# Rescheduling of the post-attention pipeline, split expert-input loads, zero fill moved to the sync queue, and engine warm-up

A Trainium2 kernel in raw Bass, reviewed for correctness before it was run.

## The reference

~~~python
import numpy as np
import jax
import jax.numpy as jnp
def _softmax(x, axis=-1):
    return jax.nn.softmax(x, axis=axis)
def _gelu(x):
    return jax.nn.gelu(x, approximate=True)
def _silu(x):
    return jax.nn.silu(x)
def _sigmoid(x):
    return jax.nn.sigmoid(x)
def _layernorm(x, axis=-1, eps=1e-05):
    m = jnp.mean(x, axis=axis, keepdims=True)
    v = jnp.var(x, axis=axis, keepdims=True)
    return (x - m) / jnp.sqrt(v + eps)
def _scatter_add(tgt, idx, src, axis=0):
    return tgt.at[idx].add(src)
def _segment_sum(src, seg, n):
    return jax.ops.segment_sum(src, seg, n)
kernel_name = 'mk_decoder_preln_d1_seqx_r8_658dee'
def setup_inputs(seed: int=0):
    np.random.seed(seed)
    _w = jnp.asarray
    def _rec_inputs():
        import jax
        import jax.numpy as jnp
        _rk = jax.random.key(seed)
        x = -0.000125 + 0.9999 * jax.random.normal(jax.random.fold_in(_rk, 1), (2, 512, 128), jnp.float32)
        _lenS = 512 - jax.random.randint(jax.random.fold_in(_rk, 7), (2,), 0, max(1, 512 // 4) + 1, jnp.int32)
        _lenS2 = 32 - jax.random.randint(jax.random.fold_in(_rk, 8), (2,), 0, max(1, 32 // 4) + 1, jnp.int32)
        _ctx_768P = jax.random.normal(jax.random.fold_in(_rk, 11), (2, 16, 96), jnp.float32)
        _ctx_768c = jax.random.dirichlet(jax.random.fold_in(_rk, 511), 0.3 * jnp.ones((16,), jnp.float32), (2, 32))
        _ctx_768t = jnp.einsum('bsk,bkd->bsd', _ctx_768c, _ctx_768P)
        _ctx_768t = _ctx_768t * jax.lax.rsqrt(jnp.mean(jnp.square(_ctx_768t)) + 1e-12) * 0.953939
        ctx_768 = 0.00272024 + 0.999456 * (_ctx_768t + 0.3 * jax.random.normal(jax.random.fold_in(_rk, 611), (2, 32, 96), jnp.float32))
        return (x, ctx_768)
    x, ctx_768 = _rec_inputs()
    def _L0_attn_setup():
        import jax, jax.numpy as jnp
        import numpy as np
        N_HEAD = 16
        NEG_BIG = 10000000000.0
        key = jax.random.key(seed)
        k1, k2, k3 = jax.random.split(key, 3)
        B, T, D = (2, 256, 128)
        x = jax.random.normal(k1, (B, T, D), dtype=jnp.float32)
        W_attn = jax.random.normal(k2, (D, 3 * D), dtype=jnp.float32) * 0.02
        b_attn = jnp.zeros((3 * D,), dtype=jnp.float32)
        W_proj = jax.random.normal(k3, (D, D), dtype=jnp.float32) * 0.02
        b_proj = jnp.zeros((D,), dtype=jnp.float32)
        return {'x': x, 'W_attn': W_attn, 'b_attn': b_attn, 'W_proj': W_proj, 'b_proj': b_proj}
    _L0_attn_all = _L0_attn_setup()
    _L0_attn_in = {k: v for k, v in _L0_attn_all.items() if k in ('W_attn', 'b_attn', 'W_proj', 'b_proj')}
    del _L0_attn_all
    def _L0_xattn_setup():
        import jax, jax.numpy as jnp
        import numpy as np
        B, N, M = (8, 512, 77)
        Q_DIM, CTX_DIM = (128, 96)
        H, D = (16, 64)
        INNER = H * D
        key = jax.random.key(seed)
        ks = jax.random.split(key, 7)
        x = jax.random.normal(ks[0], (B, N, Q_DIM), dtype=jnp.float32)
        context = jax.random.normal(ks[1], (B, M, CTX_DIM), dtype=jnp.float32)
        Wq = jax.random.normal(ks[2], (Q_DIM, INNER), dtype=jnp.float32) * Q_DIM ** (-0.5)
        Wk = jax.random.normal(ks[3], (CTX_DIM, INNER), dtype=jnp.float32) * CTX_DIM ** (-0.5)
        Wv = jax.random.normal(ks[4], (CTX_DIM, INNER), dtype=jnp.float32) * CTX_DIM ** (-0.5)
        Wo = jax.random.normal(ks[5], (INNER, Q_DIM), dtype=jnp.float32) * INNER ** (-0.5)
        bo = jax.random.normal(ks[6], (Q_DIM,), dtype=jnp.float32) * 0.01
        return {'x': x, 'context': context, 'Wq': Wq, 'Wk': Wk, 'Wv': Wv, 'Wo': Wo, 'bo': bo}
    _L0_xattn_all = _L0_xattn_setup()
    _L0_xattn_in = {k: v for k, v in _L0_xattn_all.items() if k in ('Wq', 'Wk', 'Wv', 'Wo', 'bo')}
    del _L0_xattn_all
    def _L0_ffn_setup():
        import jax, jax.numpy as jnp
        import numpy as np
        S, B, H, I, E = (64, 2, 128, 352, 8)
        key = jax.random.key(seed)
        ks = jax.random.split(key, 5)
        return {'hidden_states': jax.random.normal(ks[0], (S, B, H), dtype=jnp.float32), 'router_w': jax.random.normal(ks[1], (E, H), dtype=jnp.float32) * 0.02, 'gate_w': jax.random.normal(ks[2], (E, I, H), dtype=jnp.float32) * 0.02, 'up_w': jax.random.normal(ks[3], (E, I, H), dtype=jnp.float32) * 0.02, 'down_w': jax.random.normal(ks[4], (E, H, I), dtype=jnp.float32) * 0.02}
    _L0_ffn_all = _L0_ffn_setup()
    _L0_ffn_in = {k: v for k, v in _L0_ffn_all.items() if k in ('router_w', 'gate_w', 'up_w', 'down_w')}
    del _L0_ffn_all
    return {'x': x, 'ctx_768': ctx_768, 'L0_attn_W_attn': _L0_attn_in['W_attn'], 'L0_attn_b_attn': _L0_attn_in['b_attn'], 'L0_attn_W_proj': _L0_attn_in['W_proj'], 'L0_attn_b_proj': _L0_attn_in['b_proj'], 'L0_xattn_Wq': _L0_xattn_in['Wq'], 'L0_xattn_Wk': _L0_xattn_in['Wk'], 'L0_xattn_Wv': _L0_xattn_in['Wv'], 'L0_xattn_Wo': _L0_xattn_in['Wo'], 'L0_xattn_bo': _L0_xattn_in['bo'], 'L0_ffn_router_w': _L0_ffn_in['router_w'], 'L0_ffn_gate_w': _L0_ffn_in['gate_w'], 'L0_ffn_up_w': _L0_ffn_in['up_w'], 'L0_ffn_down_w': _L0_ffn_in['down_w']}
def reference(x, ctx_768, L0_attn_W_attn, L0_attn_b_attn, L0_attn_W_proj, L0_attn_b_proj, L0_xattn_Wq, L0_xattn_Wk, L0_xattn_Wv, L0_xattn_Wo, L0_xattn_bo, L0_ffn_router_w, L0_ffn_gate_w, L0_ffn_up_w, L0_ffn_down_w):
    import jax
    import jax.numpy as jnp
    def _L0_attn_ref(x, W_attn, b_attn, W_proj, b_proj):
        import jax, jax.numpy as jnp
        import numpy as np
        N_HEAD = 16
        NEG_BIG = 10000000000.0
        B, T, D = x.shape
        H = N_HEAD
        dh = D // H
        qkv = x @ W_attn + b_attn
        q, k, v = jnp.split(qkv, 3, axis=-1)
        q = q.reshape(B, T, H, dh).transpose(0, 2, 1, 3)
        k = k.reshape(B, T, H, dh).transpose(0, 2, 1, 3)
        v = v.reshape(B, T, H, dh).transpose(0, 2, 1, 3)
        w = jnp.einsum('bhqd,bhkd->bhqk', q, k)
        w = w / jnp.sqrt(jnp.float32(dh))
        bias = jnp.tril(jnp.ones((T, T), dtype=w.dtype))
        w = w * bias - NEG_BIG * (1.0 - bias)
        w = jax.nn.softmax(w, axis=-1)
        a = jnp.einsum('bhqk,bhkd->bhqd', w, v)
        a = a.transpose(0, 2, 1, 3).reshape(B, T, D)
        return a @ W_proj + b_proj
    def _L0_xattn_ref(x, context, Wq, Wk, Wv, Wo, bo):
        import jax, jax.numpy as jnp
        import numpy as np
        B, N, M = (8, 512, 77)
        Q_DIM, CTX_DIM = (128, 96)
        H, D = (16, 64)
        INNER = H * D
        scale = D ** (-0.5)
        def heads(t):
            b, s, _ = t.shape
            return t.reshape(b, s, H, D).transpose(0, 2, 1, 3)
        q = heads(x @ Wq)
        k = heads(context @ Wk)
        v = heads(context @ Wv)
        scores = jnp.einsum('bhid,bhjd->bhij', q, k) * scale
        attn = jax.nn.softmax(scores, axis=-1)
        out = jnp.einsum('bhij,bhjd->bhid', attn, v)
        out = out.transpose(0, 2, 1, 3).reshape(x.shape[0], x.shape[1], INNER)
        return out @ Wo + bo
    def _L0_ffn_ref(hidden_states, router_w, gate_w, up_w, down_w):
        import jax, jax.numpy as jnp
        import numpy as np
        S, B, H, I, E = (64, 2, 128, 352, 8)
        router_logits = jnp.einsum('sbh,eh->sbe', hidden_states, router_w)
        routing_indices = jnp.argmax(router_logits, axis=-1)
        out = jnp.zeros_like(hidden_states)
        for e in range(E):
            mask = (routing_indices == e)[..., None]
            xe = jnp.where(mask, hidden_states, 0.0)
            g = jnp.einsum('sbh,ih->sbi', xe, gate_w[e])
            u = jnp.einsum('sbh,ih->sbi', xe, up_w[e])
            ye = jnp.einsum('sbi,hi->sbh', jax.nn.silu(g) * u, down_w[e])
            out = out + jnp.where(mask, ye, 0.0)
        return out
    x = x + _L0_attn_ref(_layernorm(x, axis=-1), L0_attn_W_attn, L0_attn_b_attn, L0_attn_W_proj, L0_attn_b_proj)
    x = x + _L0_xattn_ref(_layernorm(x, axis=-1), ctx_768, L0_xattn_Wq, L0_xattn_Wk, L0_xattn_Wv, L0_xattn_Wo, L0_xattn_bo)
    x = x + _L0_ffn_ref(_layernorm(x, axis=-1), L0_ffn_router_w, L0_ffn_gate_w, L0_ffn_up_w, L0_ffn_down_w)
    return x
_drawn_inputs = setup_inputs
def setup_inputs(seed=0):
    import zlib
    import numpy as np
    out = dict(_drawn_inputs(seed))
    spreads = {'L0_attn_b_attn': (0.0, 0.425), 'L0_attn_b_proj': (0.0, 0.1)}
    factors = {'L0_attn_W_attn': 8.0,
     'L0_attn_W_proj': 3.21,
     'L0_xattn_bo': 6.196,
     'L0_ffn_router_w': 7.184,
     'L0_ffn_gate_w': 6.902,
     'L0_ffn_up_w': 6.842,
     'L0_ffn_down_w': 6.835}
    for name, (base, spread) in spreads.items():
        noise = np.random.default_rng([zlib.crc32(name.encode()), seed]).standard_normal(out[name].shape)
        drawn = base * np.exp(spread * noise) if base else spread * noise
        out[name] = jnp.asarray(drawn.astype(out[name].dtype))
    for name, factor in factors.items():
        out[name] = (out[name] * factor).astype(out[name].dtype)
    return out
~~~

## The kernel before

This version passed the check below.

Parts that the change does not touch are left out, as marked.

~~~python
from contextlib import ExitStack
import concourse.bass as bass
from concourse import mybir
F32 = mybir.dt.float32
BF16 = mybir.dt.bfloat16
I32 = mybir.dt.int32
ALU = mybir.AluOpType
ACT = mybir.ActivationFunctionType
AX = mybir.AxisListType
P = 128
B, T, D = 2, 512, 128
QT = T // P
NT = B * QT
H, DH = 16, 8
GH = 4
NG = B * H // GH
GPB = H // GH
SC = 9 * DH
MP = 2
SA = SC + MP
VW = 32
CT, CW = 32, 96
XH, XD = 16, 64
XC = XH * XD // P
XS = XH * CT
E, I = 8, 352
IC = 3
IR = I - 2 * P
PW = 2 * D + 1
NS = (NT * P + E * (P - 1)) // P
YB = 4
EPS = 1e-5
UNITS = 12
KU = 2 * QT
CONST_W = 3 * P + E * NT + NS * E + E + NT
SPLIT = {"q": 0, "k": 1}
def max_units():
    units = []
    for qt in reversed(range(QT)):
        heads = {3: 1, 2: 1, 1: 2, 0: 2}[qt]
        units += [(qt, j, heads) for j in range(0, GH, heads)]
    return units
def decoder_layer(nc, x, ctx_t, w_attn, b_attn_qk, b_attn_v, w_proj, b_proj, wq_t, wk, wv, wo, bo,
                  router_t, gate_up, down, consts, out):
    units = max_units()
    assert len(units) == UNITS
    with ExitStack() as ctx:
        def sb(name, shape, dt=F32):
            return ctx.enter_context(nc.sbuf_tensor(name, shape, dt))
        def sem(name):
            return ctx.enter_context(nc.semaphore(name))
        q_parts_dram = nc.dram_tensor("q_parts_dram", (B, H, 3, DH, T), BF16, kind="Internal").ap()
        k_parts_dram = nc.dram_tensor("k_parts_dram", (B, H, 5, DH, T), BF16, kind="Internal").ap()
        routed_dram = nc.dram_tensor("routed_dram", (NS * P, PW), F32, kind="Internal").ap()
# ... lines 55 to 137 left out
        slot_f = sb("slot_f", [P, NT])
        slot = sb("slot", [P, NT], I32)
        past = sb("past", [P, NS, E])
        tile_expert_f = sb("tile_expert_f", [P, 2, NS])
        tile_expert = sb("tile_expert", [P, 2, NS], I32)
        empty_row = sb("empty_row", [P, PW])
        routed_t = sb("routed_t", [P, 2, P])
        act_gate = sb("act_gate", [P, 2, I])
        hidden = sb("hidden", [P, 2, I])
        ps = ctx.enter_context(nc.psum_tensor("ps", [P, 8, T], F32))
        names = """x0_in x1_in ln1_sums w_attn_in bias_in const_in ctx_in wkv_in wqo_in proj_in xbias_in router_in experts_in
            const_ready ones_ready dve_chain act_chain pool_chain pe_chain
            ln1_stats rstd1 xn_ready xn_tr xn_t_ready qk_mm qk_read v_mm v_ready
            full_ready hi_ready rest_ready mid_ready low_ready parts_out0 parts_out1 stack0_first stack0_in stack1_first stack1_in ones_in
            kt_mm kt_read vt_mm vt_read kv_blk_zero a_mm a_read bm_mm bm_read
            unit_ready unit_read mparts_ready m_tr m_t_ready m_rows_even m_rows_odd
            st_ready exp_done masked v_copied pv_done o_copied o_tr attn_ready
            attn_tr attn_t_ready x1_mm x1_ready x1b_ready ln2_stats rstd2 xn2_ready xn2_tr xn2_t_ready
            xs_mm xs_taken xsub_ready xexp_done xinv_ready xp_ready xp_tr xp_t_ready x2_mm x2_ready
            ln3_stats rstd3 xn3_ready xn3_tr xn3_t_ready logits_mm chosen_ready counts_mm counts_read slot_ready
            experts_known zero_ready zero_out scattered routed_in routed_tr routed_t_ready
            gate_mm up_mm silu_done hidden_ready hidden_tr hidden_t_ready y_mm y_ready out_done0 out_done1 out_done2 out_done3
            tokens_ready vg_ready xb_ready""".split()
        s = {n: sem(n) for n in names}
        block = ctx.enter_context(nc.Block())
        def bank(n):
            return ps[:, n, :]
        S_BANK = (0, 1)
        ST_BANK = (2, 4)
        O_BANK = 6
        MISC = 7
        @block.sync
        def _(sp):
            sp.dma_start(x_sb[:, 0:QT, :], x[0].rearrange("(t p) d -> p t d", p=P)).then_inc(s["x0_in"], 16)
            sp.dma_start(cst[:], consts).then_inc(s["const_in"], 16)
            sp.dma_start(w_attn_sb[:], w_attn).then_inc(s["w_attn_in"], 16)
            sp.dma_start(x_sb[:, QT:NT, :], x[1].rearrange("(t p) d -> p t d", p=P)).then_inc(s["x1_in"], 16)
            sp.dma_start(ctx_sb[:], ctx_t).then_inc(s["ctx_in"], 16)
            sp.dma_start(wk_sb, wk).then_inc(s["wkv_in"], 16)
            sp.dma_start(wv_sb, wv).then_inc(s["wkv_in"], 16)
            sp.dma_start(wq_sb, wq_t.rearrange("(c p) d -> p c d", p=P)).then_inc(s["wqo_in"], 16)
            sp.dma_start(wo_sb, wo.rearrange("(c p) d -> p c d", p=P)).then_inc(s["wqo_in"], 16)
            for b in range(B):
                out_sem = s[f"parts_out{b}"]
                for p, ready in enumerate(("hi_ready", "mid_ready", "low_ready")):
                    for w, dst, places in ((0, q_parts_dram, (p,)), (1, k_parts_dram, (p, p + 3)[:2 if p < 2 else 1])):
                        sp.wait_ge(s[ready], 2 * b + w + 1)
                        for place in places:
                            sp.dma_start(dst[b, :, place], part[:, w, p, b, :]).then_inc(out_sem, 16)
                sp.wait_ge(out_sem, 16 * 8)
                for h0, h1, in_sem in ((0, GH, s[f"stack{b}_first"]), (GH, H, s[f"stack{b}_in"])):
                    for r in range(3):
                        rows, hs = slice(r * 3 * DH, (r + 1) * 3 * DH), slice(b * H + h0, b * H + h1)
                        sp.dma_start(qs[rows, hs, :],
                                     q_parts_dram[b, h0:h1].rearrange("h c d t -> (c d) h t"))\
                            .then_inc(in_sem, 16)
                        sp.dma_start(ks[rows, hs, :],
                                     k_parts_dram[b, h0:h1, r:r + 3].rearrange("h c d t -> (c d) h t"))\
                            .then_inc(in_sem, 16)
            for i in range(NG):
                sp.wait_ge(s["m_t_ready"], i + 1)
                for c in range(MP):
                    sp.dma_start(qs[SC + c:SC + c + 1, GH * i:GH * (i + 1), :],
                                 m_t[GH * c:GH * (c + 1), :]).then_inc(s["m_rows_odd" if i % 2 else "m_rows_even"], 16)
            sp.wait_ge(s["st_ready"], KU * NG)
            sp.dma_start(gate_up_sb, gate_up).then_inc(s["experts_in"], 16)
            sp.dma_start(down_sb, down).then_inc(s["experts_in"], 16)
            sp.wait_ge(s["scattered"], 16 * NT)
            for n in range(3):
                k = NS // 3
                sp.dma_start(routed[:, n * k:(n + 1) * k, :],
                             routed_dram[n * k * P:(n + 1) * k * P].rearrange("(s p) d -> p s d", p=P))\
                    .then_inc(s["routed_in"], 16)
        @block.scalar
        def _(act):
            def copy(dst, src):
                return nc.scalar.activation(dst, src, ACT.Copy)
            act.dma_start(b_qk_sb[:], b_attn_qk).then_inc(s["bias_in"], 16)
            act.dma_start(b_v_sb[:], b_attn_v.partition_broadcast(P)).then_inc(s["bias_in"], 16)
            act.dma_start(w_proj_sb[:], w_proj).then_inc(s["proj_in"], 16)
            act.dma_start(b_proj_sb[:], b_proj.partition_broadcast(P)).then_inc(s["xbias_in"], 16)
            act.dma_start(bo_sb[:], bo.partition_broadcast(P)).then_inc(s["xbias_in"], 16)
            act.dma_start(router_sb[:], router_t).then_inc(s["router_in"], 16)
            act.wait_ge(s["ones_ready"], 1)
            act.dma_start(ks[SC:SA, :, :], ones_row[:, :].unsqueeze(1).to_broadcast([MP, B * H, T]))\
                .then_inc(s["ones_in"], 16)
            act.wait_ge(s["zero_ready"], 2)
            act.dma_start(routed_dram.rearrange("(s p) d -> p s d", p=P),
                          empty_row[:, :].unsqueeze(1).to_broadcast([P, NS, PW])).then_inc(s["zero_out"], 16)
            def qk_parts(b):
                act.wait_ge(s["xn_tr"], b + 1)
                copy(xn_t[:, b, :], bank(b)).then_inc(s["xn_t_ready"], 1)
                act.wait_ge(s["bias_in"], 32)
                for w in range(2):
                    n = 2 * b + w
                    act.wait_ge(s["qk_mm"], n + 1)
                    nc.scalar.activation(full[:, w, b, :], bank(2 + w), ACT.Identity,
                                         bias=b_qk_sb[:, w:w + 1]).then_inc(s["full_ready"], 1)
# ... lines 236 to 242 left out
            for w, (mm, read, blk) in enumerate((("kt_mm", "kt_read", k_blk), ("vt_mm", "vt_read", v_blk))):
                act.wait_ge(s[mm], 1)
                for half in range(2):
                    rows = slice(64 * half, 64 * half + 64)
# ... lines 247 to 278 left out
            for i in range(NG + 1):
# ... lines 280 to 285 left out
                if i < NG:
                    for kt in range(1, QT):
                        exps(i, kt)
            def st_a(t):
                act.wait_ge(s["attn_tr"], t + 1)
                copy(tr_sb[:, 0, :], bank(0)[:, 0:P]).then_inc(s["attn_t_ready"], 1)
            def st_c(t):
                act.wait_ge(s["xn2_tr"], t + 1)
                copy(tr_sb[:, 1, :], bank(1)[:, 0:P]).then_inc(s["xn2_t_ready"], 1)
            def st_d(t):
                act.wait_ge(s["xsub_ready"], t + 1)
                nc.scalar.activation(xe[:, t % 2, :], xe[:, t % 2, :], ACT.Exp,
                                     scale=float(XD) ** -0.5).then_inc(s["xexp_done"], 1)
            def st_e(t):
                act.wait_ge(s["xp_tr"], t + 1)
                if t >= 2:
                    act.wait_ge(s["x2_mm"], t - 1)
                copy(xp_t[:, t % 2, :], bank(4)).then_inc(s["xp_t_ready"], 1)
            def st_f(t):
                act.wait_ge(s["xn3_tr"], t + 1)
                copy(tr_sb[:, 2, :], bank(0)[:, P:2 * P]).then_inc(s["xn3_t_ready"], 1)
            for step in range(NT + 4):
                for fn, lag in ((st_a, 0), (st_e, 3), (st_c, 1), (st_f, 4), (st_d, 2)):
                    if 0 <= step - lag < NT:
                        fn(step - lag)
            def mx_a(n):
                act.wait_ge(s["routed_tr"], n + 1)
                if n >= 2:
                    act.wait_ge(s["up_mm"], n - 1)
                copy(routed_t[:, n % 2, :], bank(0)[:, 0:P]).then_inc(s["routed_t_ready"], 1)
            def mx_b(n):
                act.wait_ge(s["gate_mm"], n + 1)
# ... lines 318 to 321 left out
            def mx_c(n):
                act.wait_ge(s["hidden_tr"], n + 1)
                if n >= 2:
                    act.wait_ge(s["y_mm"], n - 1)
                copy(hidden_t[:, n % 2, 0:2, :], bank(5)[:, 0:2 * P].rearrange("p (c q) -> p c q", c=2))
                copy(hidden_t[0:IR, n % 2, 2, :], bank(5)[0:IR, 2 * P:3 * P]).then_inc(s["hidden_t_ready"], 1)
            for step in range(NS + 2):
                for fn, lag in ((mx_a, 0), (mx_b, 1), (mx_c, 2)):
                    if 0 <= step - lag < NS:
                        fn(step - lag)
        @block.gpsimd
        def _(pool):
            nc.gpsimd.memset(ones_row[:], 1.0).then_inc(s["ones_ready"], 1)
            nc.gpsimd.memset(neg_half[:], -0.5).then_inc(s["pool_chain"], 1)
            nc.gpsimd.memset(empty_row[:, 0:2 * D], 0.0).then_inc(s["zero_ready"], 1)
            nc.gpsimd.memset(empty_row[:, 2 * D:PW].bitcast(I32), 2 * NT * P).then_inc(s["zero_ready"], 1)
            pool.wait_ge(s["pool_chain"], 1)
            chain = [1]
            def link(ins):
                chain[0] += 1
                ins.then_inc(s["pool_chain"], 1)
                pool.wait_ge(s["pool_chain"], chain[0])
            def inv_std(ln, lo, hi, name):
                link(nc.gpsimd.tensor_scalar(var_eps[:, ln, lo:hi], mv[:, ln, lo:hi, 1], EPS, None, ALU.add))
                nc.gpsimd.tensor_tensor(rstd[:, ln, lo:hi], var_eps[:, ln, lo:hi], neg_half[:, lo:hi], ALU.pow)\
                    .then_inc(s[name], 1)
            for b in range(B):
                pool.wait_ge(s["ln1_stats"], QT * (b + 1))
                inv_std(0, b * QT, (b + 1) * QT, "rstd1")
            link(nc.gpsimd.memset(vg[:], 0.0))
            link(nc.gpsimd.memset(vg[:, :, :, DH:DH + 1], 1.0))
            nc.gpsimd.memset(k_blk[:], 0.0).then_inc(s["kv_blk_zero"], 1)
            nc.gpsimd.memset(v_blk[:], 0.0).then_inc(s["kv_blk_zero"], 1)
            pool.wait_ge(s["x0_in"], 16)
            pool.wait_ge(s["x1_in"], 16)
            pool.wait_ge(s["xbias_in"], 32)
            nc.gpsimd.tensor_tensor(xb[:], x_sb[:], b_proj_sb[:, :].unsqueeze(1).to_broadcast([P, NT, D]), ALU.add)\
                .then_inc(s["xb_ready"], 1)
            pool.wait_ge(s["v_ready"], B)
            for i in range(NG):
                for kt in range(QT):
                    if i >= 1:
                        pool.wait_ge(s["pv_done"], QT * (i - 1) + kt + 1)
                    nc.gpsimd.tensor_copy(vg[:, kt, :, 0:DH],
                                          v_sb[:, QT * (i // GPB) + kt, GH * (i % GPB):GH * (i % GPB) + GH, :])\
                        .then_inc(s["vg_ready"], 1)
                    for pair in range(2):
                        pool.wait_ge(s["exp_done"], KU * i + 2 * kt + pair + 1)
                        blk = probs[:, kt, 2 * pair:2 * pair + 2, kt * P:(kt + 1) * P]
                        nc.gpsimd.affine_select(out=blk, in_=blk, compare_op=ALU.is_ge, fill=0.0, base=0,
                                                pattern=[[0, 2], [1, P]], channel_multiplier=-1)\
                            .then_inc(s["masked"], 1)
            def st_b(t):
                pool.wait_ge(s["ln2_stats"], t + 1)
                inv_std(1, t, t + 1, "rstd2")
                nc.gpsimd.tensor_tensor(x1b[:, t, :], x1[:, t, :], bo_sb[:], ALU.add).then_inc(s["x1b_ready"], 1)
            def st_d(t):
                pool.wait_ge(s["xinv_ready"], t + 1)
                if t >= 2:
                    pool.wait_ge(s["xp_tr"], t - 1)
                nc.gpsimd.tensor_tensor(xp[:, t % 2, :].rearrange("p (h j) -> p h j", h=XH),
                                        xe[:, t % 2, :].rearrange("p (h j) -> p h j", h=XH),
                                        xs_sum[:, t % 2, :].unsqueeze(2).to_broadcast([P, XH, CT]), ALU.mult)\
                    .then_inc(s["xp_ready"], 1)
            def st_e(t):
                pool.wait_ge(s["ln3_stats"], t + 1)
                inv_std(2, t, t + 1, "rstd3")
            for step in range(NT + 3):
                for fn, lag in ((st_b, 0), (st_d, 2), (st_e, 3)):
                    if 0 <= step - lag < NT:
                        fn(step - lag)
            pool.wait_ge(s["slot_ready"], 1)
            pool.wait_ge(s["zero_out"], 16)
            for t in range(NT):
                nc.gpsimd.indirect_dma_start(routed_dram, bass.IndirectOffsetOnAxis(ap=slot[:, t:t + 1], axis=0),
                                             row[:, t, :], None).then_inc(s["scattered"], 16)
            for n in range(NS):
                pool.wait_ge(s["y_ready"], n + 1)
                nc.gpsimd.indirect_dma_start(
                    out.rearrange("b t d -> (b t) d"),
                    bass.IndirectOffsetOnAxis(ap=routed[:, n, 2 * D:PW].bitcast(I32), axis=0),
                    y_sb[:, n % YB, :], None, bounds_check=NT * P - 1, oob_is_err=False)\
                    .then_inc(s[f"out_done{n % YB}"], 16)
            for k in range(YB):
                pool.wait_ge(s[f"out_done{k}"], 16 * len(range(k, NS, YB)))
        @block.vector
        def _(dve):
            chain = [0]
            def link(ins):
                chain[0] += 1
                ins.then_inc(s["dve_chain"], 1)
                dve.wait_ge(s["dve_chain"], chain[0])
            v = nc.vector
            def stats(ln, t, src, name):
                link(v.bn_stats(stat[:, ln, t, :], src))
                v.bn_aggr(mv[:, ln, t, :], stat[:, ln, t, :]).then_inc(s[name], 1)
            def normalise(dst, src, ln, t):
                return v.tensor_scalar(dst, src, mv[:, ln, t, 0:1], rstd[:, ln, t:t + 1], ALU.subtract, ALU.mult)
            for b in range(B):
                dve.wait_ge(s[f"x{b}_in"], 16)
                for t in range(b * QT, (b + 1) * QT):
                    v.bn_stats(stat[:, 0, t, :], x_sb[:, t, :]).then_inc(s["ln1_sums"], 1)
                for t in range(b * QT, (b + 1) * QT):
                    dve.wait_ge(s["ln1_sums"], t + 1)
                    v.bn_aggr(mv[:, 0, t, :], stat[:, 0, t, :]).then_inc(s["ln1_stats"], 1)
                if b == 0:
                    v.memset(ones_bf[:], 1.0)
                    v.memset(zeros_e[:], 0.0)
                    dve.wait_ge(s["const_in"], 16)
                    v.tensor_copy(cbf[:], cst[:, 0:3 * P]).then_inc(s["const_ready"], 1)
                    v.tensor_copy(row_token, token_number)
# ... lines 433 to 436 left out
            for b in range(B):
# ... lines 438 to 449 left out
                dve.wait_ge(s["v_mm"], b + 1)
                dve.wait_ge(s["bias_in"], 32)
                v.tensor_tensor(v_sb[:, b * QT:(b + 1) * QT, :, :].rearrange("p t h d -> p t (h d)"),
                                ps[:, 6 + b, :].rearrange("p (t n) -> p t n", t=QT),
                                b_v_sb[:, :].unsqueeze(1).to_broadcast([P, QT, D]), ALU.add)\
                    .then_inc(s["v_ready"], 1)
            def maxima(i, lo, hi):
                if lo == 0 and i >= 2:
                    dve.wait_ge(s["mparts_ready"], i - 1)
                for u in range(lo, hi):
# ... lines 460 to 462 left out
                    v.tensor_reduce(mx[:, i % 2, qt, j:j + heads],
                                    bank(S_BANK[u % 2])[:, 0:heads * w].rearrange("p (h k) -> p h k", h=heads),
                                    AX.X, ALU.max).then_inc(s["unit_read"], 1)
            def max_parts(i):
                dve.wait_ge(s["unit_read"], UNITS * (i + 1))
# ... lines 468 to 471 left out
                v.scalar_tensor_tensor(out=low, in0=mx[:, i % 2], scalar=-1.0, in1=hi, op0=ALU.mult,
                                       op1=ALU.subtract).then_inc(s["mparts_ready"], 1)
            def attn_out(i):
                dve.wait_ge(s["o_tr"], i + 1)
# ... lines 476 to 478 left out
                v.tensor_tensor(attn[:, b * QT:(b + 1) * QT, GH * g:GH * (g + 1), :], o[:, :, :, 0:DH],
                                den[:].unsqueeze(3).to_broadcast([P, QT, GH, DH]), ALU.mult)\
                    .then_inc(s["attn_ready"], 1)
            for i in range(2):
                maxima(i, 0, UNITS)
                max_parts(i)
            for i in range(NG + 1):
                if i + 2 < NG:
                    maxima(i + 2, 0, 6)
                if i >= 1:
                    attn_out(i - 1)
                if i + 2 < NG:
                    maxima(i + 2, 6, UNITS)
                    max_parts(i + 2)
            def st_b(t):
                dve.wait_ge(s["x1_mm"], t + 1)
                if t == 0:
                    dve.wait_ge(s["xb_ready"], 1)
                v.tensor_tensor(x1[:, t, :], bank(2)[:, 0:P], xb[:, t, :], ALU.add).then_inc(s["x1_ready"], 1)
                dve.wait_ge(s["x1_ready"], t + 1)
                stats(1, t, x1[:, t, :], "ln2_stats")
            def st_c(t):
                dve.wait_ge(s["rstd2"], t + 1)
                dve.wait_ge(s["ln2_stats"], t + 1)
                if t >= 2:
                    dve.wait_ge(s["xn2_tr"], t - 1)
                normalise(xn2[:, t % 2, :], x1[:, t, :], 1, t).then_inc(s["xn2_ready"], 1)
            def st_d(t):
                dve.wait_ge(s["xs_mm"], t + 1)
                sc = bank(6 + t % 2).rearrange("p (h j) -> p h j", h=XH)
                link(v.tensor_reduce(xm[:, t % 2, :], sc, AX.X, ALU.max))
                if t >= 2:
                    dve.wait_ge(s["xp_ready"], t - 1)
                v.tensor_tensor(xe[:, t % 2, :].rearrange("p (h j) -> p h j", h=XH), sc,
                                xm[:, t % 2, :].unsqueeze(2).to_broadcast([P, XH, CT]), ALU.subtract)\
                    .then_inc(s["xsub_ready"], 1)
            def st_d2(t):
                dve.wait_ge(s["xexp_done"], t + 1)
                link(v.tensor_reduce(xs_sum[:, t % 2, :], xe[:, t % 2, :].rearrange("p (h j) -> p h j", h=XH),
                                     AX.X, ALU.add))
                v.reciprocal(xs_sum[:, t % 2, :], xs_sum[:, t % 2, :]).then_inc(s["xinv_ready"], 1)
            def st_e(t):
                dve.wait_ge(s["x2_mm"], t + 1)
                dve.wait_ge(s["x1b_ready"], t + 1)
                v.tensor_tensor(x2[:, t, :], bank(3)[:, 0:P], x1b[:, t, :], ALU.add).then_inc(s["x2_ready"], 1)
                dve.wait_ge(s["x2_ready"], t + 1)
                stats(2, t, x2[:, t, :], "ln3_stats")
            def st_e2(t):
                dve.wait_ge(s["rstd3"], t + 1)
                dve.wait_ge(s["ln3_stats"], t + 1)
                normalise(xn3[:, t, :], x2[:, t, :], 2, t).then_inc(s["xn3_ready"], 1)
            for step in range(NT + 4):
                for fn, lag in ((st_c, 1), (st_e2, 4), (st_d, 2), (st_b, 0), (st_d2, 2), (st_e, 3)):
                    if 0 <= step - lag < NT:
                        fn(step - lag)
            dve.wait_ge(s["logits_mm"], NT)
            lg = bank(5)[:, 0:NT * E].rearrange("p (t e) -> p t e", t=NT)
            def over_e(ap):
                return ap.unsqueeze(2).to_broadcast([P, NT, E])
            def over_t(ap):
                return ap.unsqueeze(1).to_broadcast([P, NT, E])
            link(v.tensor_reduce(logit_max[:], lg, AX.X, ALU.max))
            link(v.tensor_tensor(first[:], lg, over_e(logit_max[:]), ALU.is_equal))
            link(v.tensor_tensor(first[:], first[:], over_t(first_rank), ALU.mult))
            link(v.tensor_reduce(first_max[:], first[:], AX.X, ALU.max))
            link(v.tensor_tensor(chosen[:], first[:], over_e(first_max[:]), ALU.is_equal))
            v.tensor_copy(chosen_bf[:], chosen[:]).then_inc(s["chosen_ready"], 1)
            dve.wait_ge(s["counts_mm"], 1)
# ... lines 547 to 558 left out
            link(v.tensor_tensor(past[:], tiles_end[:].unsqueeze(1).to_broadcast([P, NS, E]), tile_index, ALU.is_le))
            link(v.tensor_reduce(tile_expert_f[:, 0, :], past[:], AX.X, ALU.add))
            link(v.tensor_scalar(tile_expert_f[:, 1, :], tile_expert_f[:, 0, :], float(E - 1), float(IC * D),
                                 ALU.min, ALU.mult))
            link(v.tensor_scalar(tile_expert_f[:, 0, :], tile_expert_f[:, 0, :], float(E - 1), float(2 * I),
                                 ALU.min, ALU.mult))
            v.tensor_copy(tile_expert[:], tile_expert_f[:]).then_inc(s["experts_known"], 1)
            def mx_b(n):
                dve.wait_ge(s["silu_done"], n + 1)
                dve.wait_ge(s["up_mm"], n + 1)
                if n >= 2:
                    dve.wait_ge(s["hidden_tr"], n - 1)
                v.tensor_tensor(hidden[:, n % 2, :], bank(3 + n % 2)[:, 0:I], act_gate[:, n % 2, :], ALU.mult)\
                    .then_inc(s["hidden_ready"], 1)
            def mx_d(n):
                dve.wait_ge(s["y_mm"], n + 1)
                if n == 0:
                    dve.wait_ge(s["routed_in"], 16 * 3)
                if n >= YB:
                    dve.wait_ge(s[f"out_done{n % YB}"], 16 * (n // YB))
                v.tensor_tensor(y_sb[:, n % YB, :], bank(6 + n % 2)[:, 0:D], routed[:, n, D:2 * D], ALU.add)\
                    .then_inc(s["y_ready"], 1)
            for step in range(NS + 3):
                for fn, lag in ((mx_b, 1), (mx_d, 3)):
                    if 0 <= step - lag < NS:
                        fn(step - lag)
        @block.tensor
        def _(pe):
            def mm(o, lhs, rhs, start=True, stop=True):
                return nc.tensor.matmul(o, lhs, rhs, start=start, stop=stop)
            pe.wait_ge(s["const_in"], 16)
            def qkv(b):
                for t in range(QT):
                    n = b * QT + t
                    pe.wait_ge(s["xn_ready"], n + 1)
                    last = nc.tensor.transpose(bank(b)[:, t * P:(t + 1) * P], xn[:, n, :], ident)
                last.then_inc(s["xn_tr"], 1)
                pe.wait_ge(s["w_attn_in"], 16)
                pe.wait_ge(s["xn_t_ready"], b + 1)
                for w in range(2):
                    if b >= 1:
                        pe.wait_ge(s["hi_ready"], w + 1)
                    mm(bank(2 + w), w_attn_sb[:, w * D:(w + 1) * D], xn_t[:, b, :]).then_inc(s["qk_mm"], 1)
                for t in range(QT):
                    last = mm(bank(6 + b)[:, t * D:(t + 1) * D], xn_t[:, b, t * P:(t + 1) * P],
                              w_attn_sb[:, 2 * D:3 * D])
                last.then_inc(s["v_mm"], 1)
            qkv(0)
            pe.wait_ge(s["ctx_in"], 16)
            pe.wait_ge(s["wkv_in"], 32)
            for w, (name, wt) in enumerate((("kt_mm", wk_sb), ("vt_mm", wv_sb))):
                for c in range(XC):
                    last = mm(bank(4 + w)[:, c * B * CT:(c + 1) * B * CT], wt[:, c * P:(c + 1) * P], ctx_sb[:])
                last.then_inc(s[name], 1)
            qkv(1)
            pe.wait_ge(s["wqo_in"], 32)
            pe.wait_ge(s["kt_read"], 2)
            pe.wait_ge(s["v_ready"], B)
# ... lines 617 to 669 left out
            def o_transposes(i):
                pe.wait_ge(s["o_copied"], i + 1)
                pe.wait_ge(s["m_t_ready"], min(i + 3, NG))
                if i >= 1:
                    pe.wait_ge(s["attn_ready"], i)
# ... lines 675 to 687 left out
            for i in range(NG + 1):
# ... lines 689 to 691 left out
                for kt in range(QT):
# ... lines 693 to 698 left out
                    if i + 2 < NG:
                        scores(i + 2, 3 * kt + 1, 3 * kt + 2)
                    if kt >= 1 and i < NG:
                        weighted(i, kt - 1)
                    if kt == 0 and i >= 1:
                        weighted(i - 1, QT - 1)
                    if kt == 0 and i + 1 < NG:
                        max_transposes(i + 1)
                    if kt == 1 and i >= 1:
                        o_transposes(i - 1)
                    if i + 2 < NG:
                        scores(i + 2, 3 * kt + 2, 3 * kt + 3)
            pe.wait_ge(s["proj_in"], 16)
            def st_a(t):
                if t == 0:
                    pe.wait_ge(s["attn_ready"], NG)
                if t >= 5:
                    pe.wait_ge(s["xn3_t_ready"], t - 4)
                nc.tensor.transpose(bank(0)[:, 0:P], attn[:, t].rearrange("p h d -> p (h d)"), ident)\
                    .then_inc(s["attn_tr"], 1)
            def st_a2(t):
                pe.wait_ge(s["attn_t_ready"], t + 1)
                if t >= 1:
                    pe.wait_ge(s["x1_ready"], t)
                mm(bank(2)[:, 0:D], tr_sb[:, 0, :], w_proj_sb[:]).then_inc(s["x1_mm"], 1)
            def st_c(t):
                pe.wait_ge(s["xn2_ready"], t + 1)
                if t >= 1:
                    pe.wait_ge(s["xn2_t_ready"], t)
                nc.tensor.transpose(bank(1)[:, 0:P], xn2[:, t % 2, :], ident).then_inc(s["xn2_tr"], 1)
            def st_c2(t):
                pe.wait_ge(s["xn2_t_ready"], t + 1)
                if t >= 2:
                    pe.wait_ge(s["xsub_ready"], t - 1)
                mm(bank(6 + t % 2), tr_sb[:, 1, :], a_sb[:, t // QT, :]).then_inc(s["xs_mm"], 1)
            def st_e(t):
                pe.wait_ge(s["xp_ready"], t + 1)
                if t >= 1:
                    pe.wait_ge(s["xp_t_ready"], t)
                for c in range(4):
                    last = nc.tensor.transpose(bank(4)[:, c * P:(c + 1) * P], xp[:, t % 2, c * P:(c + 1) * P], ident)
                last.then_inc(s["xp_tr"], 1)
            def st_e2(t):
                pe.wait_ge(s["xp_t_ready"], t + 1)
                if t >= 1:
                    pe.wait_ge(s["x2_ready"], t)
                for c in range(4):
                    last = mm(bank(3)[:, 0:D], xp_t[:, t % 2, c * P:(c + 1) * P], bm_sb[:, t // QT, c, :],
                              start=(c == 0), stop=(c == 3))
                last.then_inc(s["x2_mm"], 1)
            def st_f(t):
                pe.wait_ge(s["xn3_ready"], t + 1)
                pe.wait_ge(s["attn_t_ready"], min(t + 5, NT))
                if t >= 1:
                    pe.wait_ge(s["xn3_t_ready"], t)
                nc.tensor.transpose(bank(0)[:, P:2 * P], xn3[:, t, :], ident).then_inc(s["xn3_tr"], 1)
            def st_f2(t):
                pe.wait_ge(s["xn3_t_ready"], t + 1)
                if t == 0:
                    pe.wait_ge(s["router_in"], 16)
                mm(bank(5)[:, t * E:(t + 1) * E], tr_sb[:, 2, :], router_sb[:]).then_inc(s["logits_mm"], 1)
            for step in range(NT + 4):
                for fn, lag in ((st_a, 0), (st_e, 3), (st_c, 1), (st_f, 4),
                                (st_a2, 0), (st_e2, 3), (st_c2, 1), (st_f2, 4)):
                    if 0 <= step - lag < NT:
                        fn(step - lag)
            pe.wait_ge(s["chosen_ready"], 1)
            pe.wait_ge(s["xsub_ready"], NT)
            for t in range(NT):
                last = mm(bank(6)[:, 0:E], ones_bf[:], chosen_bf[:, t, :], start=(t == 0), stop=(t == NT - 1))
            mm(bank(7)[:, 0:NT * E], before_bf, chosen_bf[:].rearrange("p t e -> p (t e)"), stop=False)
            for back in range(1, NT):
                last = mm(bank(7)[:, back * E:NT * E], ones_bf[:],
                          chosen_bf[:, 0:NT - back].rearrange("p t e -> p (t e)"), start=False, stop=(back == NT - 1))
            last.then_inc(s["counts_mm"], 1)
            pe.wait_ge(s["experts_in"], 32)
            pe.wait_ge(s["experts_known"], 1)
            def mx_a(n):
                pe.wait_ge(s["routed_in"], 16 * 3)
                if n >= 1:
                    pe.wait_ge(s["routed_t_ready"], n)
                nc.tensor.transpose(bank(0)[:, 0:P], routed[:, n, 0:D], ident).then_inc(s["routed_tr"], 1)
            def mx_b(n):
                off = pe.value_load(tile_expert[0:1, 0, n:n + 1], min_val=0, max_val=(E - 1) * 2 * I)
                pe.wait_ge(s["routed_t_ready"], n + 1)
                if n >= 2:
                    pe.wait_ge(s["silu_done"], n - 1)
                mm(bank(1 + n % 2)[:, 0:I], routed_t[:, n % 2, :], gate_up_sb[:, bass.ds(off, I)])\
                    .then_inc(s["gate_mm"], 1)
                if n >= 2:
                    pe.wait_ge(s["hidden_ready"], n - 1)
                mm(bank(3 + n % 2)[:, 0:I], routed_t[:, n % 2, :], gate_up_sb[:, bass.ds(off + I, I)])\
                    .then_inc(s["up_mm"], 1)
            def mx_c(n):
# ... lines 793 to 813 left out
def kernel(**inputs):
# ... lines 815 to 825 left out
    consts[:, o0:o0 + E * NT] = _np.tile(P * _np.arange(NT), E)
# ... lines 827 to 854 left out
    for name, v in arrays.items():
        v = _np.ascontiguousarray(v)
        feed[f"in_{name}"] = v
        args[name] = nc.dram_tensor(f"in_{name}", v.shape, _mybir.dt.from_np(v.dtype), kind="ExternalInput").ap()
    out = nc.dram_tensor("out_0", (B, T, D), F32, kind="ExternalOutput").ap()
# ... lines 860 to 863 left out
~~~

## The change

The change shortens stalls around and after self-attention. VectorE's chained steps are split into single instructions with their own semaphores, and these are interleaved across token tiles. The residual/LN3 additions move one step later, and router transposes move to lag 5. The zero fill of `routed_dram` becomes eight small DMAs inside SP's m-row loop, and the routed rows return in four growing chunks so the first expert tile can start early. Twelve zero matmuls and one dummy Exp warm TensorE and ScalarE while the inputs load.

~~~diff
--- before.py
+++ after.py
@@ -27,8 +27,10 @@
 IC = 3
 IR = I - 2 * P
 PW = 2 * D + 1
 NS = (NT * P + E * (P - 1)) // P
+READS = ((0, 1), (1, 3), (3, 7), (7, NS))
+WARM = 12
 YB = 4
 EPS = 1e-5
 UNITS = 12
 KU = 2 * QT
@@ -143,20 +145,22 @@
         empty_row = sb("empty_row", [P, PW])
         routed_t = sb("routed_t", [P, 2, P])
         act_gate = sb("act_gate", [P, 2, I])
         hidden = sb("hidden", [P, 2, I])
+        warm = sb("warm", [P, T], BF16)
+        warm_act = sb("warm_act", [P, 1])
         ps = ctx.enter_context(nc.psum_tensor("ps", [P, 8, T], F32))
-        names = """x0_in x1_in ln1_sums w_attn_in bias_in const_in ctx_in wkv_in wqo_in proj_in xbias_in router_in experts_in
+        names = """x0_in x1_in warm_ready ln1_sums w_attn_in bias_in const_in ctx_in wkv_in wqo_in proj_in xbias_in router_in experts_in
             const_ready ones_ready dve_chain act_chain pool_chain pe_chain
             ln1_stats rstd1 xn_ready xn_tr xn_t_ready qk_mm qk_read v_mm v_ready
             full_ready hi_ready rest_ready mid_ready low_ready parts_out0 parts_out1 stack0_first stack0_in stack1_first stack1_in ones_in
             kt_mm kt_read vt_mm vt_read kv_blk_zero a_mm a_read bm_mm bm_read
             unit_ready unit_read mparts_ready m_tr m_t_ready m_rows_even m_rows_odd
             st_ready exp_done masked v_copied pv_done o_copied o_tr attn_ready
             attn_tr attn_t_ready x1_mm x1_ready x1b_ready ln2_stats rstd2 xn2_ready xn2_tr xn2_t_ready
-            xs_mm xs_taken xsub_ready xexp_done xinv_ready xp_ready xp_tr xp_t_ready x2_mm x2_ready
+            xs_mm ln2_sums ln3_sums xmax_ready xsum_ready xsub_ready xexp_done xinv_ready xp_ready xp_tr xp_t_ready x2_mm x2_ready
             ln3_stats rstd3 xn3_ready xn3_tr xn3_t_ready logits_mm chosen_ready counts_mm counts_read slot_ready
-            experts_known zero_ready zero_out scattered routed_in routed_tr routed_t_ready
+            experts_known zero_ready zero_out scattered routed_in0 routed_in1 routed_in2 routed_in3 routed_tr routed_t_ready
             gate_mm up_mm silu_done hidden_ready hidden_tr hidden_t_ready y_mm y_ready out_done0 out_done1 out_done2 out_done3
             tokens_ready vg_ready xb_ready""".split()
         s = {n: sem(n) for n in names}
         block = ctx.enter_context(nc.Block())
@@ -195,20 +199,24 @@
                                      k_parts_dram[b, h0:h1, r:r + 3].rearrange("h c d t -> (c d) h t"))\
                             .then_inc(in_sem, 16)
             for i in range(NG):
                 sp.wait_ge(s["m_t_ready"], i + 1)
+                n0, n1 = 2 * i, min(2 * i + 2, NS)
                 for c in range(MP):
                     sp.dma_start(qs[SC + c:SC + c + 1, GH * i:GH * (i + 1), :],
                                  m_t[GH * c:GH * (c + 1), :]).then_inc(s["m_rows_odd" if i % 2 else "m_rows_even"], 16)
+                if i == 0:
+                    sp.wait_ge(s["zero_ready"], 2)
+                sp.dma_start(routed_dram[n0 * P:n1 * P].rearrange("(s p) d -> p s d", p=P),
+                             empty_row[:, :].unsqueeze(1).to_broadcast([P, n1 - n0, PW])).then_inc(s["zero_out"], 16)
             sp.wait_ge(s["st_ready"], KU * NG)
             sp.dma_start(gate_up_sb, gate_up).then_inc(s["experts_in"], 16)
             sp.dma_start(down_sb, down).then_inc(s["experts_in"], 16)
             sp.wait_ge(s["scattered"], 16 * NT)
-            for n in range(3):
-                k = NS // 3
-                sp.dma_start(routed[:, n * k:(n + 1) * k, :],
-                             routed_dram[n * k * P:(n + 1) * k * P].rearrange("(s p) d -> p s d", p=P))\
-                    .then_inc(s["routed_in"], 16)
+            for c, (n0, n1) in enumerate(READS):
+                sp.dma_start(routed[:, n0:n1, :],
+                             routed_dram[n0 * P:n1 * P].rearrange("(s p) d -> p s d", p=P))\
+                    .then_inc(s[f"routed_in{c}"], 16)
         @block.scalar
         def _(act):
             def copy(dst, src):
                 return nc.scalar.activation(dst, src, ACT.Copy)
@@ -220,11 +228,10 @@
             act.dma_start(router_sb[:], router_t).then_inc(s["router_in"], 16)
             act.wait_ge(s["ones_ready"], 1)
             act.dma_start(ks[SC:SA, :, :], ones_row[:, :].unsqueeze(1).to_broadcast([MP, B * H, T]))\
                 .then_inc(s["ones_in"], 16)
-            act.wait_ge(s["zero_ready"], 2)
-            act.dma_start(routed_dram.rearrange("(s p) d -> p s d", p=P),
-                          empty_row[:, :].unsqueeze(1).to_broadcast([P, NS, PW])).then_inc(s["zero_out"], 16)
+            act.wait_ge(s["warm_ready"], 1)
+            nc.scalar.activation(warm_act[:], warm[:, 0:1], ACT.Exp)
             def qk_parts(b):
                 act.wait_ge(s["xn_tr"], b + 1)
                 copy(xn_t[:, b, :], bank(b)).then_inc(s["xn_t_ready"], 1)
                 act.wait_ge(s["bias_in"], 32)
@@ -303,10 +310,10 @@
                 copy(xp_t[:, t % 2, :], bank(4)).then_inc(s["xp_t_ready"], 1)
             def st_f(t):
                 act.wait_ge(s["xn3_tr"], t + 1)
                 copy(tr_sb[:, 2, :], bank(0)[:, P:2 * P]).then_inc(s["xn3_t_ready"], 1)
-            for step in range(NT + 4):
-                for fn, lag in ((st_a, 0), (st_e, 3), (st_c, 1), (st_f, 4), (st_d, 2)):
+            for step in range(NT + 5):
+                for fn, lag in ((st_a, 0), (st_f, 5), (st_c, 1), (st_d, 2), (st_e, 3)):
                     if 0 <= step - lag < NT:
                         fn(step - lag)
             def mx_a(n):
                 act.wait_ge(s["routed_tr"], n + 1)
@@ -330,8 +337,9 @@
                     if 0 <= step - lag < NS:
                         fn(step - lag)
         @block.gpsimd
         def _(pool):
+            nc.gpsimd.memset(warm[:], 0.0).then_inc(s["warm_ready"], 1)
             nc.gpsimd.memset(ones_row[:], 1.0).then_inc(s["ones_ready"], 1)
             nc.gpsimd.memset(neg_half[:], -0.5).then_inc(s["pool_chain"], 1)
             nc.gpsimd.memset(empty_row[:, 0:2 * D], 0.0).then_inc(s["zero_ready"], 1)
             nc.gpsimd.memset(empty_row[:, 2 * D:PW].bitcast(I32), 2 * NT * P).then_inc(s["zero_ready"], 1)
@@ -373,8 +381,9 @@
                             .then_inc(s["masked"], 1)
             def st_b(t):
                 pool.wait_ge(s["ln2_stats"], t + 1)
                 inv_std(1, t, t + 1, "rstd2")
+            def st_b2(t):
                 nc.gpsimd.tensor_tensor(x1b[:, t, :], x1[:, t, :], bo_sb[:], ALU.add).then_inc(s["x1b_ready"], 1)
             def st_d(t):
                 pool.wait_ge(s["xinv_ready"], t + 1)
                 if t >= 2:
@@ -385,14 +394,14 @@
                     .then_inc(s["xp_ready"], 1)
             def st_e(t):
                 pool.wait_ge(s["ln3_stats"], t + 1)
                 inv_std(2, t, t + 1, "rstd3")
-            for step in range(NT + 3):
-                for fn, lag in ((st_b, 0), (st_d, 2), (st_e, 3)):
+            for step in range(NT + 4):
+                for fn, lag in ((st_e, 4), (st_b, 0), (st_d, 2), (st_b2, 0)):
                     if 0 <= step - lag < NT:
                         fn(step - lag)
             pool.wait_ge(s["slot_ready"], 1)
-            pool.wait_ge(s["zero_out"], 16)
+            pool.wait_ge(s["zero_out"], 16 * NG)
             for t in range(NT):
                 nc.gpsimd.indirect_dma_start(routed_dram, bass.IndirectOffsetOnAxis(ap=slot[:, t:t + 1], axis=0),
                                              row[:, t, :], None).then_inc(s["scattered"], 16)
             for n in range(NS):
@@ -489,47 +498,61 @@
                     attn_out(i - 1)
                 if i + 2 < NG:
                     maxima(i + 2, 6, UNITS)
                     max_parts(i + 2)
-            def st_b(t):
+            def heads(ap):
+                return ap.rearrange("p (h j) -> p h j", h=XH)
+            def over_keys(ap):
+                return ap.unsqueeze(2).to_broadcast([P, XH, CT])
+            def x1_add(t):
                 dve.wait_ge(s["x1_mm"], t + 1)
                 if t == 0:
                     dve.wait_ge(s["xb_ready"], 1)
                 v.tensor_tensor(x1[:, t, :], bank(2)[:, 0:P], xb[:, t, :], ALU.add).then_inc(s["x1_ready"], 1)
+            def ln2_sums(t):
                 dve.wait_ge(s["x1_ready"], t + 1)
-                stats(1, t, x1[:, t, :], "ln2_stats")
-            def st_c(t):
+                v.bn_stats(stat[:, 1, t, :], x1[:, t, :]).then_inc(s["ln2_sums"], 1)
+            def ln2_stats(t):
+                dve.wait_ge(s["ln2_sums"], t + 1)
+                v.bn_aggr(mv[:, 1, t, :], stat[:, 1, t, :]).then_inc(s["ln2_stats"], 1)
+            def norm2(t):
                 dve.wait_ge(s["rstd2"], t + 1)
                 dve.wait_ge(s["ln2_stats"], t + 1)
                 if t >= 2:
                     dve.wait_ge(s["xn2_tr"], t - 1)
                 normalise(xn2[:, t % 2, :], x1[:, t, :], 1, t).then_inc(s["xn2_ready"], 1)
-            def st_d(t):
+            def xmax(t):
                 dve.wait_ge(s["xs_mm"], t + 1)
-                sc = bank(6 + t % 2).rearrange("p (h j) -> p h j", h=XH)
-                link(v.tensor_reduce(xm[:, t % 2, :], sc, AX.X, ALU.max))
+                v.tensor_reduce(xm[:, t % 2, :], heads(bank(6 + t % 2)), AX.X, ALU.max).then_inc(s["xmax_ready"], 1)
+            def xsub(t):
+                dve.wait_ge(s["xmax_ready"], t + 1)
                 if t >= 2:
                     dve.wait_ge(s["xp_ready"], t - 1)
-                v.tensor_tensor(xe[:, t % 2, :].rearrange("p (h j) -> p h j", h=XH), sc,
-                                xm[:, t % 2, :].unsqueeze(2).to_broadcast([P, XH, CT]), ALU.subtract)\
-                    .then_inc(s["xsub_ready"], 1)
-            def st_d2(t):
+                v.tensor_tensor(heads(xe[:, t % 2, :]), heads(bank(6 + t % 2)), over_keys(xm[:, t % 2, :]),
+                                ALU.subtract).then_inc(s["xsub_ready"], 1)
+            def xsum(t):
                 dve.wait_ge(s["xexp_done"], t + 1)
-                link(v.tensor_reduce(xs_sum[:, t % 2, :], xe[:, t % 2, :].rearrange("p (h j) -> p h j", h=XH),
-                                     AX.X, ALU.add))
+                v.tensor_reduce(xs_sum[:, t % 2, :], heads(xe[:, t % 2, :]), AX.X, ALU.add).then_inc(s["xsum_ready"], 1)
+            def xinv(t):
+                dve.wait_ge(s["xsum_ready"], t + 1)
                 v.reciprocal(xs_sum[:, t % 2, :], xs_sum[:, t % 2, :]).then_inc(s["xinv_ready"], 1)
-            def st_e(t):
+            def x2_add(t):
                 dve.wait_ge(s["x2_mm"], t + 1)
                 dve.wait_ge(s["x1b_ready"], t + 1)
                 v.tensor_tensor(x2[:, t, :], bank(3)[:, 0:P], x1b[:, t, :], ALU.add).then_inc(s["x2_ready"], 1)
+            def ln3_sums(t):
                 dve.wait_ge(s["x2_ready"], t + 1)
-                stats(2, t, x2[:, t, :], "ln3_stats")
-            def st_e2(t):
+                v.bn_stats(stat[:, 2, t, :], x2[:, t, :]).then_inc(s["ln3_sums"], 1)
+            def ln3_stats(t):
+                dve.wait_ge(s["ln3_sums"], t + 1)
+                v.bn_aggr(mv[:, 2, t, :], stat[:, 2, t, :]).then_inc(s["ln3_stats"], 1)
+            def norm3(t):
                 dve.wait_ge(s["rstd3"], t + 1)
                 dve.wait_ge(s["ln3_stats"], t + 1)
                 normalise(xn3[:, t, :], x2[:, t, :], 2, t).then_inc(s["xn3_ready"], 1)
             for step in range(NT + 4):
-                for fn, lag in ((st_c, 1), (st_e2, 4), (st_d, 2), (st_b, 0), (st_d2, 2), (st_e, 3)):
+                for fn, lag in ((xmax, 2), (x2_add, 4), (norm2, 1), (ln3_sums, 4), (xsub, 2), (x1_add, 0),
+                                (ln3_stats, 4), (ln2_sums, 0), (xsum, 2), (ln2_stats, 0), (norm3, 4), (xinv, 2)):
                     if 0 <= step - lag < NT:
                         fn(step - lag)
             dve.wait_ge(s["logits_mm"], NT)
             lg = bank(5)[:, 0:NT * E].rearrange("p (t e) -> p t e", t=NT)
@@ -571,10 +594,11 @@
                 v.tensor_tensor(hidden[:, n % 2, :], bank(3 + n % 2)[:, 0:I], act_gate[:, n % 2, :], ALU.mult)\
                     .then_inc(s["hidden_ready"], 1)
             def mx_d(n):
                 dve.wait_ge(s["y_mm"], n + 1)
-                if n == 0:
-                    dve.wait_ge(s["routed_in"], 16 * 3)
+                for c, (n0, _) in enumerate(READS):
+                    if n == n0:
+                        dve.wait_ge(s[f"routed_in{c}"], 16)
                 if n >= YB:
                     dve.wait_ge(s[f"out_done{n % YB}"], 16 * (n // YB))
                 v.tensor_tensor(y_sb[:, n % YB, :], bank(6 + n % 2)[:, 0:D], routed[:, n, D:2 * D], ALU.add)\
                     .then_inc(s["y_ready"], 1)
@@ -585,8 +609,11 @@
         @block.tensor
         def _(pe):
             def mm(o, lhs, rhs, start=True, stop=True):
                 return nc.tensor.matmul(o, lhs, rhs, start=start, stop=stop)
+            pe.wait_ge(s["warm_ready"], 1)
+            for _ in range(WARM):
+                mm(bank(7), warm[:, 0:P], warm[:])
             pe.wait_ge(s["const_in"], 16)
             def qkv(b):
                 for t in range(QT):
                     n = b * QT + t
@@ -711,10 +738,10 @@
             pe.wait_ge(s["proj_in"], 16)
             def st_a(t):
                 if t == 0:
                     pe.wait_ge(s["attn_ready"], NG)
-                if t >= 5:
-                    pe.wait_ge(s["xn3_t_ready"], t - 4)
+                if t >= 6:
+                    pe.wait_ge(s["xn3_t_ready"], t - 5)
                 nc.tensor.transpose(bank(0)[:, 0:P], attn[:, t].rearrange("p h d -> p (h d)"), ident)\
                     .then_inc(s["attn_tr"], 1)
             def st_a2(t):
                 pe.wait_ge(s["attn_t_ready"], t + 1)
@@ -747,20 +774,20 @@
                               start=(c == 0), stop=(c == 3))
                 last.then_inc(s["x2_mm"], 1)
             def st_f(t):
                 pe.wait_ge(s["xn3_ready"], t + 1)
-                pe.wait_ge(s["attn_t_ready"], min(t + 5, NT))
+                pe.wait_ge(s["attn_t_ready"], min(t + 6, NT))
                 if t >= 1:
                     pe.wait_ge(s["xn3_t_ready"], t)
                 nc.tensor.transpose(bank(0)[:, P:2 * P], xn3[:, t, :], ident).then_inc(s["xn3_tr"], 1)
             def st_f2(t):
                 pe.wait_ge(s["xn3_t_ready"], t + 1)
                 if t == 0:
                     pe.wait_ge(s["router_in"], 16)
                 mm(bank(5)[:, t * E:(t + 1) * E], tr_sb[:, 2, :], router_sb[:]).then_inc(s["logits_mm"], 1)
-            for step in range(NT + 4):
-                for fn, lag in ((st_a, 0), (st_e, 3), (st_c, 1), (st_f, 4),
-                                (st_a2, 0), (st_e2, 3), (st_c2, 1), (st_f2, 4)):
+            for step in range(NT + 5):
+                for fn, lag in ((st_a, 0), (st_f, 5), (st_a2, 0), (st_c, 1), (st_f2, 5), (st_e, 3),
+                                (st_c2, 1), (st_e2, 3)):
                     if 0 <= step - lag < NT:
                         fn(step - lag)
             pe.wait_ge(s["chosen_ready"], 1)
             pe.wait_ge(s["xsub_ready"], NT)
@@ -773,9 +800,11 @@
             last.then_inc(s["counts_mm"], 1)
             pe.wait_ge(s["experts_in"], 32)
             pe.wait_ge(s["experts_known"], 1)
             def mx_a(n):
-                pe.wait_ge(s["routed_in"], 16 * 3)
+                for c, (n0, _) in enumerate(READS):
+                    if n == n0:
+                        pe.wait_ge(s[f"routed_in{c}"], 16)
                 if n >= 1:
                     pe.wait_ge(s["routed_t_ready"], n)
                 nc.tensor.transpose(bank(0)[:, 0:P], routed[:, n, 0:D], ident).then_inc(s["routed_tr"], 1)
             def mx_b(n):
~~~

## The check

The check is the build for the chip, then a run in the instruction-level simulator with its race detector on. The run must end, and the outputs must be finite and agree with the reference within bounds. The ways it can end:

A. it passes
B. a data race: two accesses to the same memory (SBUF, PSUM or DRAM) that nothing orders, a PSUM bank conflict among them
C. a semaphore race: a wait that different increments can meet, or an increment or clear that is not ordered with a wait and can change what the wait sees
D. deadlock or hang: instructions wait on each other for ever, whether the build finds the cycle, the simulator stops, or the run times out
E. NaN or inf turns up in an output or on the way
F. wrong values: finite, but they differ from the reference by more than the check allows
G. a read of memory that was never written or still holds another tile's data, or an access out of bounds
H. the build refuses the kernel: no space, an operand or instruction that the hardware rules do not allow, or a check of the builder such as low-precision accumulation
I. the chip stops the program with an error

## The review, before the run

Constants: NT=8, NG=8, NS=15, QT=4, XH=16.

**Deadlock across the new orders.** The risky waits in step k are these:
- PE `st_f(k-5)` needs `norm3(k-5)`, which is in DVE step k-1. It also needs `attn_t_ready` ≥ k+1, which comes from ACT's first action of step k.
- PE `st_c(k-1)` needs `norm2(k-1)`. In DVE step k only `xmax(k-2)` and `x2_add(k-4)` precede it, and both need PE step k-1.
- PE `st_e2(k-3)` needs ACT `st_e(k-3)`, which sits behind ACT `st_d(k-2)`. That needs `xsub(k-2)`, which comes before `x1_add(k)` in DVE order.
- DVE `norm3(k-4)` needs Pool `st_e(k-4)`, now first in Pool's step. That needs only `ln3_stats(k-4)`, earlier in the same DVE step.
- Pool `st_d(k-2)` needs `xinv(k-2)`, the last action of DVE step k, whose predecessors need only Pool's first action.

No cycle was found. Loop lengths are right: DVE and Pool run 12 steps (lag 4 reaches t=7), and PE and ACT run 13 (lag 5 reaches t=7).

**Bank 0, shared by `st_a` and `st_f`.** The Trainium skill's PSUM page makes a PE write beside an ACT read of one bank an error, even at other columns. `st_f(t)` now follows `st_a(t+5)` and waits `min(t + 6, NT)`, so ACT's copy is finished. `st_f(0)` is in step 5, so the first `st_a` that must wait is t=6, for `xn3_t_ready` ≥ 1. The code has `if t >= 6` with `t - 5`. The two offsets moved together.

**Banks 1 to 7 in the pipeline.**
- Banks 1, 2, 3 and 4 keep their previous-reader waits: `xn2_t_ready`, `x1_ready`, `x2_ready`, `xp_t_ready`.
- Banks 6/7: `st_c2(t)` waits `xsub_ready` ≥ t-1. `xsub` itself waits `xmax_ready`, so both reads are over.
- Bank 5 is read only after all eight logits.

**Double-buffered SBUF.**
- `xe`: `xsub(t)` waits `xp_ready` ≥ t-1, which implies Pool, `xsum` and Exp of t-2 are over.
- `xs_sum`: `xsum(t)` follows that same wait, and `xinv` waits `xsum_ready`.
- `xm`: `xmax(t)` waits `xs_mm`, which follows `xsub(t-2)` through PE.
- `xn2`, `xp` and `xp_t` keep their t-1 waits.
- `stat`, `mv`, `x1` and `x2` are indexed by t, and each same-engine read has its own wait.
- `st_b2` has no wait, but `st_b(t)` earlier in the step waited `ln2_stats`, which follows `x1_ready`.

**Zero fill.** Ranges 0–2, 2–4, …, 14–15 cover all 15 tiles. Eight DMAs give 128, and Pool waits `16 * NG` = 128 before scattering. The only wait is for the full total, so no partial count can satisfy it. SP waits `zero_ready` ≥ 2 at i=0, and Pool raises it before any wait of its own.

**Routed chunks.** READS covers 0, 1–2, 3–6 and 7–14. Each chunk has its own semaphore and one DMA of 16. PE and DVE each wait at n = 0, 1, 3, 7. Pool's index read of `routed` follows `y_ready`, which follows DVE's wait. No use of the old `routed_in` appears in the shown code.

**Warm-up.** `warm` is memset before `warm_ready`, and PE and ACT both wait on it. The matmul shapes are [128,128] and [128,512] into one bank. Bank 7 is later overwritten by PE itself; the skill's TensorE page says matmuls complete in program order, so `v_mm` covers these writes. All have start=True, so nothing accumulates from them. `warm_act` is never read.

**Names and numerics.** The new `heads` function should not disturb `maxima`, whose own `heads` must be a local unpack in omitted lines. The names list holds 123 semaphores. Arithmetic is unchanged apart from order in time.

**Least trusted place.** The SBUF allocation: `warm` adds 1 KiB per partition. Large operands such as `gate_up_sb` look like views, loaded only after `st_ready`, which hints at little free space, and most allocations are not shown. Next is whether the race detector accepts repeated unsynchronised PE writes to bank 7, though existing accumulation chains already write one bank without waits.

Chances: A 86%, B 4%, C 1%, D 2%, E 1%, F 1%, G 1%, H 4%, I 0%.

Forecast: A

## The result

The version passed the check.

## Why

The version passed, so no fault was found under its one schedule and the race detector. For the riskiest places, these lines carry the result. Every slip named below is not run.

**Bank 0, two users.** `st_a` writes columns `0:P` and `st_f` writes `P:2 * P` of the same bank, and ScalarE copies both out. With `st_f` at lag 5, PE step k runs `st_a(k)` and then `st_f(k-5)`.
- `st_f(t)` waits `min(t + 6, NT)` on `attn_t_ready`, so the copy of `st_a(t+5)` is done. The old `t + 5` would have covered only `st_a(t+4)`, which for t up to 2 leaves a PE write and a ScalarE read of one bank unordered.
- `st_a(t)` waits `xn3_t_ready` ≥ `t - 5` from t=6, so the copy of `st_f(t-6)` is done. With the old pair `t >= 5` and `t - 4`, `st_a(5)` would have waited for the copy of `st_f(0)`. `st_f(0)` stands after `st_a(5)` in PE's own code, so that would have been a deadlock.

**Lag 4 for `x2_add`.** On DVE it now stands second in the step, ahead of `xsub`. At step k it handles tile k-4, whose `st_e2` is in PE step k-1.
- At lag 3 in that place, `x2_add(k-3)` would have stood before `xsub(k-2)` in DVE order.
- It would have waited for PE `st_e2(k-3)`, which waits for ACT `st_e(k-3)`. That one stands behind ACT `st_d(k-2)`, which waits for `xsub(k-2)`. That is a cycle.
- The loops grew to match: 12 steps on Pool and 13 on PE and ACT. DVE already had 12.

**Split VectorE chains.** Each removed `link` has a replacement wait before the dependent read: `ln2_sums`, `ln3_sums`, `xmax_ready`, `xsum_ready`. Of the buffers used alternately, `xe` and `xs_sum` are held by `xp_ready` ≥ t-1 in `xsub`, and `xm` and banks 6 and 7 by `xsub_ready` ≥ t-1 in PE `st_c2`; `xn2`, `xp` and `xp_t` keep their old waits. The three `tr_sb` slots are held by PE order: the next transpose of the same kind, which ScalarE awaits before it rewrites the slot, stands after the matmul that reads the slot.

**Zero fill.** Eight DMAs cover tiles 0 to 14 and raise `zero_out` to 128. Pool waits `16 * NG` = 128 before the first scatter. Had the old wait of 16 stayed, a later zero fill could have raced with scattered rows.

**Chunked reads.** Four chunks have four semaphores, and both PE and DVE wait 16 at n = 0, 1, 3 and 7. The Trainium skill's page "DMA: Bandwidth & Descriptors" says that when DMAs in flight share a semaphore, early completions of a later one can fill an earlier count. One shared semaphore with waits of 16, 32, 48 and 64 would have been open to that. Pool reads its row numbers only after `y_ready`, behind DVE's wait.

**Warm-up.** `warm_ready` orders the memset before both readers. The twelve matmuls start and stop their own groups, and in the shown code bank 7 is next written by PE itself, in `qkv(1)`.

**Not settled.** The SBUF allocations and parts of the attention phase are left out; the pass shows only that they fit and run. No timing is shown, so nothing says whether the reordering or the warm-up saves time.

## On a chip

The pass leaves open whether the warm-up matmuls and the smaller DMAs save time. The ordering argument rests on the wait lines in the code; for a run on a chip, nothing is shown.

## The review in hindsight

The review was right. The deciding step was to treat the lag change of `st_f` as a pair of offsets: "`st_f(0)` is in step 5, so the first `st_a` that must wait is t=6", checked against `if t >= 6` and `t - 5`. Its step-by-step search for a cycle and its totals (128 for `zero_out`, 16 for each chunk) closed the other main suspicions.

Two gaps are real but small. The three `tr_sb` slots are rewritten on every trip, and the review never names them. They are safe because in PE order `st_a2`, `st_c2` and `st_f2` stand before the next transpose of their kind, whose semaphore ScalarE awaits. The deadlock search also leaves out PE `st_f2(k-5)`, which waits for ACT `st_f(k-5)`. That copy is now second in ACT's step, and nothing ahead of it there depends on `st_f2(k-5)`.

It placed least trust in SBUF space, which the shown lines could not settle; the build accepted the allocation.

## What to carry to other kernels

When a stage of a software pipeline moves to another lag, recompute every wait offset that mentions its partner, in both directions, because one stale offset can give a race and the other a deadlock. When one DMA becomes several, either wait for the new full total or give each piece that is awaited separately while others are in flight its own semaphore, since partial counts of DMAs in flight can mix. When instructions are reordered on one engine, follow each wait through the other engines' code order to see that it never returns to the waiting instruction itself or to a later one on that engine, in the same step or a later step.
